# A change to a kernel

A Trainium2 kernel in raw Bass. Each change is traced through the code before it is run; then its result is given, and at the end why.

## The inputs

From the reference program:

~~~python
kernel_name = 'mk_seq_postln_d1_jaxref_r4_38a46f'
~~~

The reference program's inputs, by name, type and shape:

~~~text
L0_attn_hidden_states: float32 [2, 2048, 256]
L0_attn_Wq: float32 [256, 1024]
L0_attn_Wk: float32 [256, 128]
L0_attn_Wv: float32 [256, 128]
L0_attn_Wo: float32 [512, 256]
L0_ffn_fast_b: float32 [16, 16]
L0_ffn_w_fc: float32 [1024, 256]
L0_ffn_w_proj: float32 [256, 1024]
L0_ffn_u: float32 [1024, 16]
L0_ffn_v: float32 [16, 256]
L0_ffn_gate: float32 []
~~~

## The kernel

This version passes the check below. Parts that the changes do not touch are left out, as marked.

~~~python
from contextlib import ExitStack
import numpy as np
import concourse.bass as bass
from concourse import mybir
F32 = mybir.dt.float32
F32R = mybir.dt.float32r
ALU = mybir.AluOpType
ACT = mybir.ActivationFunctionType
AX_X = mybir.AxisListType.X
P = 128
BATCH, SEQ, HID = 2, 2048, 256
HEADS, KVH, D = 8, 2, 64
ROT = D // 4
FFN, RANK = 1024, 16
EPS = 1e-5
CHUNK = 512
NCH = SEQ // CHUNK
PAIRS = HEADS // 2
UNITS = NCH * PAIRS
STEPS = SEQ // P
HC = HID // P
KEYCH = SEQ // CHUNK
TILES = CHUNK // P
PASSES = TILES * KEYCH
JT = FFN // P
STAGES = NCH + UNITS
RING = 4
SLOTS = 4
# ... lines 29 to 32 left out
PARTS = len(RECIP_CYCLES)
AHEAD = 3
PRIME = 4
def done(n):
    return n + PRIME
# ... lines 38 to 45 left out
def first(c, p):
    return isinstance(c, int) and c == 0 and p == 0
def exists(c, p, ahead):
    return not (isinstance(c, int) and c == NCH - 1 and p + ahead >= PAIRS)
def layer_kernel(nc, x, xT, wq, wk, wv, wo, fast_bT, w_fc, w_proj, uT, v_lr, gate, tables, ident_in, out):
    ctx = ExitStack()
    with ctx:
# ... lines 53 to 56 left out
        def sem(name):
            return ctx.enter_context(nc.semaphore(name))
        wqg_sb = sb("wqg_sb", [P, HC, 2 * HEADS * D])
        wk_sb = sb("wk_sb", [P, HC, P])
        wv_sb = sb("wv_sb", [P, HC, P])
        wo_sb = sb("wo_sb", [P, PAIRS, HID])
        wfcT = sb("wfcT", [P, HC, FFN])
        wpT = sb("wpT", [P, JT, HID], F32R)
        wp_scale = sb("wp_scale", [P, HID])
        ident = sb("ident", [P, P])
        ones = sb("ones", [P, D])
        gate_sb = sb("gate_sb", [P, 1])
        xT_sb = sb("xT_sb", [P, HC, SEQ])
        kab = sb("kab", [P, 2, KVH, SEQ], F32R)
        ka = kab[:, 0, :, :]
        kb = kab[:, 1, :, :]
        v_sb = sb("v_sb", [P, STEPS, P])
        qa = sb("qa", [P, PAIRS, 2, CHUNK], F32R)
        qb = sb("qb", [P, PAIRS, 2, CHUNK], F32R)
# ... lines 76 to 78 left out
        rot_sb = sb("rot_sb", [P, 2, CHUNK])
        high_sb = sb("high_sb", [P, 2, CHUNK], F32R)
        low_sb = sb("low_sb", [P, 2, CHUNK], F32R)
        probs = sb("probs", [P, RING, 2 * CHUNK])
# ... lines 83 to 99 left out
        high = [high_sb[:, i, :] for i in range(2)] + [acc_halves[:, i, 0, :].bitcast(F32R) for i in range(2)]
        low = [low_sb[:, i, :] for i in range(2)] + [acc_halves[:, i, 1, :].bitcast(F32R) for i in range(2)]
# ... lines 102 to 115 left out
        wfc_w = og[:, 4:8, :].rearrange("p a (b c) -> p (a b) c", c=HID)
        wp_nat = og[:, 8:12, :].rearrange("p (a b) c -> p a (b c)", a=HC)
        wp_w = og[:, 12:16, :].rearrange("p (a b) c -> p a (b c)", a=HC)
        spare = oge[:, :, :].rearrange("p a n -> p (a n)")
        uT_sb = spare[0:RANK, 0:FFN]
        v_lr_sb = spare[0:RANK, FFN:FFN + HID]
        bv_sb = spare[0:RANK, FFN + HID:FFN + 2 * HID]
        fbT_sb = maxp[0:RANK, 0, 0:RANK]
        sc = ps("sc", [P, 4, CHUNK])
        trio = ps("trio", [P, 3, CHUNK])
        ob = ps("ob", [P, CHUNK])
        mx = trio[:, 0:2, :]
# ... lines 128 to 144 stand in the diff
        y_stored = sem("y_stored")
        q_ready = sem("q_ready")
        v_ready = sem("v_ready")
# ... lines 148 to 157 left out
        ffn2_ready = sem("ffn2_ready")
# ... lines 159 to 163 left out
        q_copied = sem("q_copied")
        v_copied = sem("v_copied")
        rounded = [sem(f"rounded{i}") for i in range(SLOTS)]
# ... lines 167 to 171 left out
        relu_done = sem("relu_done")
# ... lines 173 to 183 left out
        res_done = sem("res_done")
        y2_done = sem("y2_done")
        y2_summed = sem("y2_summed")
        sq_split = sem("sq_split")
        var_ready = sem("var_ready")
        x1_done = sem("x1_done")
# ... lines 190 to 195 left out
        rope_step = [sem(f"rope_step{i}") for i in range(SLOTS)]
        low_done = [sem(f"low_done{i}") for i in range(SLOTS)]
        POOL_SEMS = [w_split, sum_a, og_step, squared, *rope_step, *low_done]
# ... lines 199 to 206 stand in the diff
            return FRONT[s][2], sum(f[2] == FRONT[s][2] for f in FRONT[:s])
        def behind(p, c):
            slot = (p + 1) % 2
            return slot, sum(f[2] == slot for f in FRONT) + c * (PAIRS // 2) + p // 2
        def uses(stage, b):
            return b * per_batch[stage[0]] + stage[1]
# ... lines 213 to 219 stand in the diff
            eng.wait_ge(tables_loaded[slot], 16 * (i + 1))
            eng.tensor_tensor(raw[slot], raw[slot], table[slot][:, 0, :], ALU.mult).then_inc(rope_step[slot], 1)
        def rope_sin(eng, stage, b):
            slot = stage[0]
            eng.tensor_tensor(rot[slot], rot[slot], table[slot][:, 1, :], ALU.mult).then_inc(rope_step[slot], 1)
        def rope_add(eng, stage, b):
            slot, i = stage[0], uses(stage, b)
            eng.wait_ge(rope_step[slot], done(3 * i + 2))
            eng.tensor_tensor(raw[slot], raw[slot], rot[slot], ALU.add).then_inc(rope_step[slot], 1)
        def rope_low(eng, stage, b):
            slot, i = stage[0], uses(stage, b)
            eng.wait_ge(rounded[slot], done(i + 1))
            eng.wait_ge(placed[slot], placed_before(stage, b))
            eng.tensor_tensor(low[slot], raw[slot], high[slot].bitcast(F32), ALU.subtract).then_inc(low_done[slot], 1)
        def add_exponentials(eng, ops, b, c, p, t, hd, summed, after=None):
            n = (b * UNITS + c * PAIRS + p) * STEPS + t
            cols = slice(hd * CHUNK, (hd + 1) * CHUNK)
            if after is not None and t >= 1:
                eng.wait_ge(after, done(n + 1))
            total, part = acc[:, p % 2, cols], probs[:, t % RING, cols]
            if t == 1:
                eng.wait_ge(probs_ready, done(2 * n + hd + 1))
                eng.wait_ge(den_ready, done(b * UNITS + c * PAIRS + p - 1))
                ops.tensor_tensor(total, probs[:, (t - 1) % RING, cols], part, ALU.add).then_inc(summed, 2)
            elif t > 1:
# ... lines 245 to 251 stand in the diff
        ROTARY_ROWS = slice(0, P, 4)
        block = ctx.enter_context(nc.Block())
        @block.sync
        def _(sp):
# ... lines 256 to 274 stand in the diff
                sp.dma_start(table[slot][rows], tables[rows, bass.ds(chunk, 1), :, :].rearrange("p a b n -> p (a b) n"))\
                  .then_inc(tables_loaded[slot], 16)
            def swap_rows(stage, number, b):
                slot = stage[0]
# ... lines 279 to 297 stand in the diff
            def step(b):
                def emit(c, p, y):
# ... lines 300 to 306 stand in the diff
                        place_max(b, c, p + 1)
# ... lines 308 to 344 stand in the diff
                    if c == 0:
                        sp.wait_ge(og_step, done(2 * UNITS * (b + 1)))
# ... lines 347 to 361 stand in the diff
                        load_residual(c + 2)
            sp.wait_ge(y_stored, 16 * (BATCH * NCH + 1))
        @block.tensor
# ... lines 365 to 411 stand in the diff
                nc.tensor.matmul(banks[:, 0, :], qa[0:D, pair, 0, queries], ka[0:D, pair // 2, keys],
                                 start=True, stop=True)
                return nc.tensor.matmul(banks[:, 1, :], qa[D:P, pair, 1, queries], kb[D:P, pair // 2, keys],
                                        start=True, stop=True)
# ... lines 416 to 423 stand in the diff
                pe.wait_ge(max8_done, done(b * UNITS + c * PAIRS + p + 1))
                nc.tensor.transpose(bank[0:2 * TILES, 0:P], max8[:, :], ident[:, :]).then_inc(mt_ready, 1)
            def scores(b, c, p, t, side_free=None):
# ... lines 427 to 432 stand in the diff
                for hd in range(2):
                    if t % 2 == 0 and hd == 1 and side_free is not None:
# ... lines 435 to 437 left out
                    bank = score_bank(t, hd)
# ... lines 439 to 532 left out
            def ffn_down(n, hidden_tiles):
                for j in hidden_tiles:
                    if j == 0:
                        pe.wait_ge(y2_done, done(n * TILES))
                    pe.wait_ge(sq_split, done(n * JT + j + 1))
                    for i in range(TILES):
                        bank = (ob if i < 2 else misc)[:, (i % 2) * HID:(i % 2 + 1) * HID]
                        for part in (sq_high, sq_low):
                            mm = nc.tensor.matmul(bank, part[:, j, i * P:(i + 1) * P], wpT[:, j, :],
                                                  start=(j == 0 and part is sq_high and i % 2 == 0),
# ... lines 543 to 589 stand in the diff
                denominators(b, NCH - 1, PAIRS - 1, misc)
# ... lines 591 to 596 left out
                for c in range(NCH):
# ... lines 598 to 603 left out
                        output_projection(first_n + c + 2, c + 2)
# ... lines 605 to 646 stand in the diff
                act.wait_ge(og_step, done(2 * unit))
                nc.scalar.copy(o_sb, ob[:, :]).then_inc(o_copied, 1)
            def exponential(b, c, p, t):
                n = (b * UNITS + c * PAIRS + p) * STEPS + t
                for hd in range(2):
                    act.wait_ge(scores_ready, done(2 * n + hd + 1))
# ... lines 653 to 656 left out
                    nc.scalar.activation(probs[:, t % RING, hd * CHUNK:(hd + 1) * CHUNK], score_bank(t, hd), ACT.Exp,
                                         scale=float(D) ** -0.5).then_inc(probs_ready, 1)
            def step(b):
                def emit(c, p, y):
# ... lines 661 to 664 left out
                    exponential(b, c, p, 2 * y + 1)
# ... lines 666 to 672 stand in the diff
                        nc.scalar.activation(e_sb, side, ACT.Exp, scale=-1.0)
                        nc.scalar.copy(g_sb, side).then_inc(gate_copied, 1)
# ... lines 675 to 688 left out
            def relu(n, j):
                act.wait_ge(sq_split, done(n * JT + j + 1 - len(relu_ring)))
                act.wait_ge(ffn1_ready, done(n * JT + j + 1))
                nc.scalar.activation(relu_ring[j % 4], mx[:, j % 2, :], ACT.Relu).then_inc(relu_done, 1)
            def round_square(n, j):
                if j == 0:
# ... lines 695 to 722 stand in the diff
                    h, cols = q // 2, slice(q % 2 * CHUNK, (q % 2 + 1) * CHUNK)
                    nc.scalar.copy(w_high[:, h, cols], wfcT[:, h, cols]).then_inc(w_rounded, 1)
# ... lines 725 to 727 left out
                for c in range(NCH):
# ... lines 729 to 737 left out
                    if c + 1 < NCH:
# ... lines 739 to 744 stand in the diff
            for s in POOL_SEMS:
                pool.sem_inc(s, PRIME)
# ... lines 747 to 756 left out
            def step(b):
                def emit(c, p, y):
# ... lines 759 to 768 left out
                    if y == 6 and not first(c, p):
                        gated(b, c, p - 1)
# ... lines 771 to 785 stand in the diff
                    pool.wait_ge(w_rounded, done(4 * b + q + 1))
                    nc.gpsimd.tensor_tensor(w_low[:, h, cols], wfcT[:, h, cols], w_high[:, h, cols].bitcast(F32),
# ... lines 788 to 790 left out
                with pool.Fori(0, NCH) as c:
                    n = b * NCH + c
                    for j in range(JT):
                        pool.wait_ge(relu_done, done(n * JT + j + 1))
                        square = relu_ring[j % 4]
                        nc.gpsimd.tensor_tensor(square, square, square, ALU.mult).then_inc(squared, 1)
        @block.vector
# ... lines 798 to 808 stand in the diff
                ins.then_inc(ln_chain, 1)
                dve.wait_ge(ln_chain, done(chain[0]))
            full, half, neg = scales[:, 0, :], scales[:, 1, :], scales[:, 2, :]
# ... lines 812 to 826 left out
            for j in range(JT):
                last = above_less_below(wfc_w[:, j, :], wfc_nat[:, j, :], j)
            link(last)
            dve.wait_ge(setup_pe, 2)
            for j in range(JT):
                last = nc.vector.scalar_tensor_tensor(
# ... lines 833 to 839 stand in the diff
                nc.vector.tensor_scalar(wp_scale[:, h * P:(h + 1) * P], ident[:, :],
                                        full[:, JT + h:JT + h + 1], None, ALU.mult)
            link(last)
            for h in range(HC):
                last = above_less_below(wp_w[:, h, :], wp_nat[:, h, :], JT + h)
            last.then_inc(setup_dve, 1)
# ... lines 846 to 860 left out
            def copy_max(b, c, p, bank):
                unit = b * UNITS + c * PAIRS + p
                dve.wait_ge(mt_ready, done(unit + 1))
                dve.wait_ge(m_placed, 16 * (unit + 1))
                nc.vector.tensor_scalar(mrow[:, :], bank[0:2 * TILES, 0:P], -1.0, None, ALU.mult)\
                  .then_inc(m_copied, 1)
# ... lines 867 to 946 left out
            def split_x1(n):
                dve.wait_ge(ffn1_ready, done(n * JT))
                for h in range(HC):
                    dve.wait_ge(x1t_copied, done(n * HC + h + 1))
                    nc.vector.tensor_tensor(x1_low[:, h, :], sc[:, h, :], x1_high[:, h, :].bitcast(F32),
                                            ALU.subtract).then_inc(x1t_split, 1)
            def split_square(n, j):
# ... lines 954 to 981 stand in the diff
                    reciprocal(b, NCH - 1, PAIRS - 1, q)
# ... lines 983 to 1001 left out
def raw_words(ap):
    return ap.bitcast(F32)
def head_order():
    half, rest = ROT // 2, list(range(ROT, D))
# ... lines 1006 to 1040 left out
~~~

## The check

Each version is built for the chip and then run in the instruction-level simulator with its race detector on. The run must end, and the outputs must be finite and agree with the reference within bounds. A version can fail by a data race, a semaphore race, a deadlock, NaN or inf, wrong values, a read of memory that it has not written, or a refusal by the build. The simulator fills memory that was never written with NaN and refuses most reads of bytes that still belong to an earlier tile.

## Change 1, to the kernel above

~~~diff
--- before.py
+++ after.py
@@ -128,17 +128,22 @@
         side = trio[:, 1, :]
         misc = trio[:, 2, :]
         wfc_loaded = sem("wfc_loaded")
-        ffn_loaded = sem("ffn_loaded")
+        wp_loaded = sem("wp_loaded")
+        small_loaded = sem("small_loaded")
+        k_loaded = sem("k_loaded")
+        q_loaded = sem("q_loaded")
         weights_loaded = sem("weights_loaded")
         setup_pe = sem("setup_pe")
         setup_act = sem("setup_act")
         setup_dve = sem("setup_dve")
         ones_set = sem("ones_set")
         kb_cleared = sem("kb_cleared")
+        late_cleared = sem("late_cleared")
         rot_cleared = sem("rot_cleared")
-        xT_loaded = sem("xT_loaded")
+        x_loaded = [sem(f"x_loaded{i}") for i in range(NCH)]
         tables_loaded = [sem(f"tables_loaded{i}") for i in range(SLOTS)]
         rot_placed = [sem(f"rot_placed{i}") for i in range(SLOTS)]
+        early = [sem(f"early{i}") for i in range(SLOTS)]
         placed = [sem(f"placed{i}") for i in range(SLOTS)]
         m_placed = sem("m_placed")
         xres_loaded = sem("xres_loaded")
@@ -199,8 +204,7 @@
         x_tiles = x.rearrange("(n i p) c -> p n i c", p=P, i=TILES)
         out_tiles = out.rearrange("(n i p) c -> p n i c", p=P, i=TILES)
         xT_v = xT.rearrange("(h p) t -> p h t", p=P)
-        FRONT = [("q", 0, 0, "dve"), ("k", 0, 1, "dve"), ("k", 1, 2, "pool"), ("k", 2, 3, "pool"),
-                 ("k", 3, 0, "pool"), ("q", 1, 1, "pool"), ("q", 2, 0, "pool")]
+        FRONT = [("k", 0, 0), ("q", 0, 1), ("k", 1, 2), ("k", 2, 3), ("k", 3, 0), ("q", 1, 1), ("q", 2, 0)]
         PRO = len(FRONT)
         per_batch = [sum(f[2] == slot for f in FRONT) + (UNITS - AHEAD + slot) // 2 * (slot < 2) for slot in range(SLOTS)]
         def front(s):
@@ -213,7 +217,30 @@
         def placed_before(stage, b, more=0):
             slot, local = stage
             local = local + more
-            return 96 * (1 + local + b * per_batch[slot])
+            return 64 * (1 + local + b * per_batch[slot])
+        def early_before(stage, b, more=0):
+            return 32 * (1 + stage[1] + more + b * per_batch[stage[0]])
+        def unit_stage(c, p):
+            if first(c, p):
+                return front(1)
+            return behind(p - AHEAD, c)
+        def k_early(n):
+            keys = slice(n * CHUNK, (n + 1) * CHUNK)
+            return [(high, 0, ka[0:D, 0, keys]), (high, 0, kb[D:P, 0, keys])]
+        def k_rest(n):
+            keys = slice(n * CHUNK, (n + 1) * CHUNK)
+            return [(low, 0, ka[D:P, 0, keys]), (high, 1, ka[0:D, 1, keys]),
+                    (low, 1, ka[D:P, 1, keys]), (high, 1, kb[D:P, 1, keys])]
+        def q_early(pair):
+            return [(high, 0, qa[0:D, pair, 0, :]), (high, 1, qa[D:P, pair, 1, :])]
+        def q_rest(pair):
+            return [(high, 0, qa[D:P, pair, 0, :]), (low, 0, qb[D:P, pair, 0, :]),
+                    (high, 1, qa[0:D, pair, 1, :]), (low, 1, qb[D:P, pair, 1, :])]
+        def place_early(eng, stage, b, targets):
+            slot = stage[0]
+            eng.wait_ge(rounded[slot], done(uses(stage, b) + 1))
+            for part, hd, dst in targets:
+                eng.dma_start(raw_words(dst), raw_words(part[slot][hd * D:(hd + 1) * D])).then_inc(early[slot], 16)
         def rope_cos(eng, stage, b):
             slot, i = stage[0], uses(stage, b)
             eng.wait_ge(rot_placed[slot], 32 * (i + 1))
@@ -245,7 +272,8 @@
                 eng.wait_ge(probs_ready, done(2 * n + hd + 1))
                 eng.wait_ge(summed, done(n))
                 ops.tensor_tensor(total, total, part, ALU.add).then_inc(summed, 1)
-        FRONT_BANKS = [misc, ob[:, :]]
+        FRONT_BANKS = [trio[:, 0, :], trio[:, 1, :], misc, ob[:, :], trio[:, 0, :], ob[:, :], trio[:, 0, :]]
+        V_BANKS = [trio[:, 1, :], misc]
         MAX_PAIRS = [sc[:, 0:2, :], sc[:, 2:4, :]]
         def score_bank(k, hd):
             return trio[:, (2 * (k % 2) + hd) % 3, :]
@@ -256,19 +284,17 @@
             sp.sem_inc(m_placed, 16)
             sp.sem_inc(y_stored, 16)
             for slot in range(SLOTS):
-                sp.sem_inc(placed[slot], 96)
+                sp.sem_inc(early[slot], 32)
+                sp.sem_inc(placed[slot], 64)
+            wq_v = wq.rearrange("(h p) n -> p h n", p=P)
+            def load_x(b, n):
+                cols = slice(n * CHUNK, (n + 1) * CHUNK)
+                sp.dma_start(xT_sb[:, :, cols], xT_v[:, :, b * SEQ + n * CHUNK:b * SEQ + (n + 1) * CHUNK])\
+                  .then_inc(x_loaded[n], 16)
+            sp.dma_start(wk_sb[:, :, :], wk.rearrange("(h p) n -> p h n", p=P)).then_inc(k_loaded, 16)
+            load_x(0, 0)
             sp.dma_start(wfc_nat, w_fc.rearrange("(j p) c -> p j c", p=P)).then_inc(wfc_loaded, 16)
-            for dst, src in (
-                    (fbT_sb, fast_bT), (v_lr_sb, v_lr), (gate_sb[:, :], gate), (uT_sb, uT), (ident[:, :], ident_in),
-                    (wp_nat, w_proj.rearrange("(h p) j -> p h j", p=P))):
-                sp.dma_start(dst, src).then_inc(ffn_loaded, 16)
-            sp.dma_start(xT_sb[:, :, :], xT_v[:, :, 0:SEQ]).then_inc(xT_loaded, 16)
-            for dst, src in (
-                    (wqg_sb[:, :, :], wq.rearrange("(h p) n -> p h n", p=P)),
-                    (wk_sb[:, :, :], wk.rearrange("(h p) n -> p h n", p=P)),
-                    (wv_sb[:, :, :], wv.rearrange("(h p) n -> p h n", p=P)),
-                    (wo_sb[:, :, :], wo.rearrange("(h p) n -> p h n", p=P))):
-                sp.dma_start(dst, src).then_inc(weights_loaded, 16)
+            sp.dma_start(wqg_sb[:, :, 0:P], wq_v[:, :, 0:P]).then_inc(q_loaded, 16)
             def load_tables(stage, b, chunk, rows=slice(None)):
                 slot = stage[0]
                 sp.wait_ge(low_done[slot], done(uses(stage, b)))
@@ -279,19 +305,12 @@
                 sp.wait_ge(q_copied, done(b * STAGES + number + 1))
                 for to, frm in ((0, 4), (4, 0)):
                     sp.dma_start(rot[slot][to::8], raw[slot][frm::8]).then_inc(rot_placed[slot], 16)
-            def place(stage, b, targets):
+            def place_rest(stage, b, targets):
                 slot = stage[0]
                 sp.wait_ge(low_done[slot], done(uses(stage, b) + 1))
                 for part, hd, dst in targets:
                     src = raw_words(part[slot][hd * D:(hd + 1) * D])
                     sp.dma_start(raw_words(dst), src).then_inc(placed[slot], 16)
-            def k_targets(n):
-                keys = slice(n * CHUNK, (n + 1) * CHUNK)
-                return [t for g in range(KVH) for t in (
-                    (high, g, ka[0:D, g, keys]), (low, g, ka[D:P, g, keys]), (high, g, kb[D:P, g, keys]))]
-            def q_targets(slot):
-                return [t for hd in range(2) for t in (
-                    (high, hd, qa[0:D, slot, hd, :]), (high, hd, qa[D:P, slot, hd, :]), (low, hd, qb[D:P, slot, hd, :]))]
             def place_max(b, c, p):
                 sp.wait_ge(m_copied, done(b * UNITS + c * PAIRS + p + 1))
                 sp.dma_start(raw_words(qb[0:1, p % PAIRS, :, :]), raw_words(mrow[:, :])).then_inc(m_placed, 16)
@@ -300,7 +319,8 @@
                     if y == 1 and has_q(c, p):
                         load_tables(behind(p, c), b, c + (p + AHEAD) // PAIRS, ROTARY_ROWS)
                     if y == 2 and behind_exists(c, p):
-                        place(behind(p - 1, c), b, q_targets((p - 1 + AHEAD) % PAIRS))
+                        place_early(sp, behind(p - 1, c), b, q_early((p - 1 + AHEAD) % PAIRS))
+                        place_rest(behind(p - 1, c), b, q_rest((p - 1 + AHEAD) % PAIRS))
                     if y == 2 and has_q(c, p):
                         swap_rows(behind(p, c), PRO + c * PAIRS + p, b)
                     if y == 6 and exists(c, p, 1):
@@ -308,37 +328,47 @@
                 return emit
             for slot in range(2):
                 load_tables((slot, 0), 0, 0)
-            with sp.Fori(0, BATCH) as b:
-                sp.wait_ge(ones_set, 4)
-                sp.wait_ge(y2_summed, done(b * NCH))
-                def front_tables(s):
-                    load_tables(front(s), b, FRONT[s][1] if FRONT[s][0] == "k" else 0,
-                                ROTARY_ROWS if FRONT[s][2] < 2 else slice(None))
-                def front_swap(s):
-                    swap_rows(front(s), s, b)
-                def front_place(s):
-                    what, n = FRONT[s][0:2]
-                    place(front(s), b, k_targets(n) if what == "k" else q_targets(n))
-                front_swap(0)
-                front_swap(1)
-                front_tables(2)
-                front_swap(2)
-                front_tables(3)
-                front_swap(3)
-                front_place(0)
-                front_place(1)
-                front_tables(4)
-                front_swap(4)
-                front_tables(5)
-                front_place(2)
-                front_swap(5)
-                front_place(3)
-                front_place(4)
-                front_tables(6)
-                front_swap(6)
-                front_place(5)
-                front_place(6)
+            for n in range(1, NCH):
+                load_x(0, n)
+            sp.dma_start(wqg_sb[:, :, P:2 * HEADS * D], wq_v[:, :, P:2 * HEADS * D]).then_inc(weights_loaded, 16)
+            def front_tables(s, b):
+                load_tables(front(s), b, FRONT[s][1] if FRONT[s][0] == "k" else 0,
+                            ROTARY_ROWS if FRONT[s][2] < 2 else slice(None))
+            def front_swap(s, b):
+                swap_rows(front(s), s, b)
+            def front_rest(s, b):
+                what, n = FRONT[s][0:2]
+                place_rest(front(s), b, k_rest(n) if what == "k" else q_rest(n))
+            def front_begin(b):
+                if b == 0:
+                    sp.wait_ge(rot_cleared, 1)
+                else:
+                    sp.wait_ge(x1_done, done(b * NCH * TILES))
+                    sp.wait_ge(res_done, done(b * NCH * TILES))
+                front_tables(2, b)
+                front_swap(0, b)
+                front_swap(1, b)
+                front_tables(3, b)
+                sp.wait_ge(late_cleared, b + 1)
+                front_swap(2, b)
+                front_swap(3, b)
+            front_begin(0)
+            for b in range(BATCH):
+                front_tables(4, b)
+                front_swap(4, b)
+                front_rest(0, b)
+                front_tables(5, b)
+                front_rest(1, b)
+                front_swap(5, b)
+                front_rest(2, b)
+                front_rest(3, b)
+                front_rest(4, b)
+                front_tables(6, b)
+                front_swap(6, b)
+                sp.wait_ge(ones_set, 3)
                 place_max(b, 0, 0)
+                front_rest(5, b)
+                front_rest(6, b)
                 attention_cycles(sp, step(b))
                 def load_residual(c):
                     n = b * NCH + c
@@ -347,15 +377,18 @@
                     sp.wait_ge(res_done, done(n * TILES))
                     sp.dma_start(xres, x_tiles[:, n, :, :]).then_inc(xres_loaded, 16)
                 load_residual(0)
-                with sp.If(b < BATCH - 1):
+                if b < BATCH - 1:
                     sp.wait_ge(gate_ready, done((b + 1) * UNITS))
-                    sp.dma_start(xT_sb[:, :, :], xT_v[:, :, SEQ:2 * SEQ]).then_inc(xT_loaded, 16)
+                    for n in range(NCH):
+                        load_x(b + 1, n)
                     for slot in range(2):
                         sp.dma_start(table[slot][ROTARY_ROWS], tables[ROTARY_ROWS, 0, :, :])\
                           .then_inc(tables_loaded[slot], 16)
                 load_residual(1)
                 for c in range(NCH):
                     n = b * NCH + c
+                    if c == NCH - 1 and b < BATCH - 1:
+                        front_begin(b + 1)
                     sp.wait_ge(post_done, done(n + 1))
                     sp.dma_start(out_tiles[:, n, :, :], yout).then_inc(y_stored, 16)
                     if c + 2 < NCH:
@@ -365,47 +398,64 @@
         def _(pe):
             for s in PE_SEMS:
                 pe.sem_inc(s, PRIME)
-            pe.wait_ge(ffn_loaded, 16 * 6)
-            nc.tensor.matmul(misc[0:RANK, 0:HID], fbT_sb, v_lr_sb, start=True, stop=True).then_inc(setup_pe, 1)
-            pe.wait_ge(setup_act, 1)
-            for j in range(JT):
-                mm = nc.tensor.matmul(sc[:, j // 2, (j % 2) * HID:(j % 2 + 1) * HID],
-                                      uT_sb[:, j * P:(j + 1) * P], bv_sb, start=True, stop=True)
-            mm.then_inc(setup_pe, 1)
-            pe.wait_ge(setup_dve, 1)
-            banks = [mx[:, 0, :], mx[:, 1, :], ob[:, :], misc]
-            for h in range(HC):
+            def setup_low_rank():
+                pe.wait_ge(small_loaded, 16 * 5)
+                nc.tensor.matmul(misc[0:RANK, 0:HID], fbT_sb, v_lr_sb, start=True, stop=True).then_inc(setup_pe, 1)
+                pe.wait_ge(setup_act, 1)
                 for j in range(JT):
-                    tr = nc.tensor.transpose(banks[2 * h + j // 4][:, (j % 4) * P:(j % 4 + 1) * P],
-                                             wfc_w[:, j, h * P:(h + 1) * P], ident[:, :])
-            tr.then_inc(setup_pe, 1)
-            pe.wait_ge(setup_dve, 2)
-            for j in range(JT):
+                    mm = nc.tensor.matmul(sc[:, j // 2, (j % 2) * HID:(j % 2 + 1) * HID],
+                                          uT_sb[:, j * P:(j + 1) * P], bv_sb, start=True, stop=True)
+                mm.then_inc(setup_pe, 1)
+            def setup_wfc_transposes():
+                pe.wait_ge(setup_dve, 1)
                 for h in range(HC):
-                    tr = nc.tensor.transpose(sc[:, j // 2, (j % 2) * HID + h * P:(j % 2) * HID + (h + 1) * P],
-                                             wp_w[:, h, j * P:(j + 1) * P], ident[:, :])
-            pe.wait_ge(setup_act, 2)
-            pe.wait_ge(ones_set, 4)
-            for i in range(2):
-                mm = nc.tensor.matmul(misc[i * D:(i + 1) * D, 0:HID], ones[:, :], wp_scale[:, :],
-                                      start=True, stop=True)
-            mm.then_inc(setup_pe, 1)
-            pe.wait_ge(setup_act, 3)
+                    for j in range(JT):
+                        tr = nc.tensor.transpose(sc[:, 2 * h + j // 4, (j % 4) * P:(j % 4 + 1) * P],
+                                                 wfc_w[:, j, h * P:(h + 1) * P], ident[:, :])
+                tr.then_inc(setup_pe, 1)
+            def setup_wp_transposes(half):
+                if half == 0:
+                    pe.wait_ge(setup_dve, 2)
+                    pe.wait_ge(q_copied, done(3))
+                else:
+                    pe.wait_ge(setup_act, 3)
+                for j in range(half * JT // 2, (half + 1) * JT // 2):
+                    for h in range(HC):
+                        at = (j % 2) * HID + h * P
+                        tr = nc.tensor.transpose(V_BANKS[j // 2 % 2][:, at:at + P],
+                                                 wp_w[:, h, j * P:(j + 1) * P], ident[:, :])
+                tr.then_inc(setup_pe, 1)
+            def setup_scale_row():
+                pe.wait_ge(q_copied, done(5))
+                for i in range(2):
+                    mm = nc.tensor.matmul(FRONT_BANKS[4][i * D:(i + 1) * D, 0:HID], ones[:, :], wp_scale[:, :],
+                                          start=True, stop=True)
+                mm.then_inc(setup_pe, 1)
             def project(w, col, chunk, semaphore, bank):
                 for h in range(HC):
                     mm = nc.tensor.matmul(bank, w[:, h, col:col + P],
                                           xT_sb[:, h, bass.ds(chunk * CHUNK, CHUNK)],
                                           start=(h == 0), stop=(h == HC - 1))
                 mm.then_inc(semaphore, 1)
-            def v_group(g, b):
-                if g >= 2:
+            def v_half(i, b):
+                g = i // 2
+                if i == 0:
+                    pe.wait_ge(weights_loaded, 16 * 3)
+                    pe.wait_ge(q_copied, done(b * STAGES + 2))
+                    if b == 0:
+                        pe.wait_ge(setup_act, 4)
+                if i == 2:
+                    pe.wait_ge(q_copied, done(b * STAGES + 3))
+                if i >= 4 and i % 2 == 0:
                     pe.wait_ge(v_copied, done(b * TILES + g - 1))
-                for i in range(TILES):
-                    tile = g * TILES + i
+                for k in range(i % 2 * 2, i % 2 * 2 + 2):
+                    tile = g * TILES + k
                     for h in range(HC):
-                        mm = nc.tensor.matmul(mx[:, g % 2, i * P:(i + 1) * P], xT_sb[:, h, tile * P:(tile + 1) * P],
+                        mm = nc.tensor.matmul(V_BANKS[g % 2][:, k * P:(k + 1) * P],
+                                              xT_sb[:, h, tile * P:(tile + 1) * P],
                                               wv_sb[:, h, :], start=(h == 0), stop=(h == HC - 1))
-                mm.then_inc(v_ready, 1)
+                if i % 2:
+                    mm.then_inc(v_ready, 1)
             def pass_of_two_heads(banks, pair, j):
                 queries = slice(j % TILES * P, (j % TILES + 1) * P)
                 keys = slice(j // TILES * CHUNK, (j // TILES + 1) * CHUNK)
@@ -416,8 +466,8 @@
             def row_max(b, c, p, j):
                 unit = b * UNITS + c * PAIRS + p
                 if j == 0 and not first(c, p):
-                    stage = behind(p - AHEAD, c)
-                    pe.wait_ge(placed[stage[0]], placed_before(stage, b, 1))
+                    stage = unit_stage(c, p)
+                    pe.wait_ge(early[stage[0]], early_before(stage, b, 1))
                 pe.wait_ge(maxed, done(unit * PASSES + j - 1))
                 pass_of_two_heads(MAX_PAIRS[j % 2], p % PAIRS, j).then_inc(max_ready, 1)
             def max_transpose(b, c, p, bank):
@@ -427,6 +477,8 @@
                 n = (b * UNITS + c * PAIRS + p) * STEPS + t
                 keys, kv = slice(t * P, (t + 1) * P), p % PAIRS // 2
                 if t == 0:
+                    stage = unit_stage(c, p)
+                    pe.wait_ge(placed[stage[0]], placed_before(stage, b, 1))
                     pe.wait_ge(m_placed, 16 * (b * UNITS + c * PAIRS + p + 2))
                 if t % 2 == 0:
                     pe.wait_ge(probs_ready, done(2 * n))
@@ -543,47 +595,93 @@
                                                   stop=(j == JT - 1 and part is sq_low and i % 2 == 1))
                         if j == JT - 1 and i % 2:
                             mm.then_inc(ffn2_ready, 1)
-            with pe.Fori(0, BATCH) as b:
-                pe.wait_ge(xT_loaded, 16 * (b + 1))
-                pe.wait_ge(y2_done, done(b * NCH * TILES))
-                pe.wait_ge(weights_loaded, 16 * 4)
-                def front_project(s):
-                    what, n = FRONT[s][0:2]
-                    if s >= 2:
-                        pe.wait_ge(q_copied, done(b * STAGES + s - 1))
-                    if what == "k":
-                        project(wk_sb, 0, n, q_ready, FRONT_BANKS[s % 2])
+            def front_project(s, b):
+                what, n = FRONT[s][0:2]
+                if s == 0 and b >= 1:
+                    pe.wait_ge(relu_done, done(b * NCH * JT))
+                if s == 2 and b >= 1:
+                    pe.wait_ge(y2_done, done(b * NCH * TILES))
+                if s == 6 and b == 0:
+                    pe.wait_ge(setup_act, 5)
+                if s >= 4:
+                    pe.wait_ge(q_copied, done(b * STAGES + (0, 0, 0, 0, 1, 4, 5)[s]))
+                if what == "k":
+                    pe.wait_ge(x_loaded[n], 16 * (b + 1))
+                    pe.wait_ge(k_loaded, 16)
+                    project(wk_sb, 0, n, q_ready, FRONT_BANKS[s])
+                else:
+                    if n == 0:
+                        pe.wait_ge(q_loaded, 16)
                     else:
-                        project(wqg_sb, n * P, 0, q_ready, FRONT_BANKS[s % 2])
+                        pe.wait_ge(weights_loaded, 16 * 3)
+                    project(wqg_sb, n * P, 0, q_ready, FRONT_BANKS[s])
+            for b in range(BATCH):
+                if b == 0:
+                    front_project(0, b)
+                    front_project(1, b)
+                    setup_low_rank()
+                front_project(2, b)
+                front_project(3, b)
+                if b == 0:
+                    setup_wfc_transposes()
+                front_project(4, b)
+                if b == 0:
+                    pe.wait_ge(setup_act, 2)
                 def front_pair(p, i):
                     pe.wait_ge(maxed, done((b * UNITS + p) * PASSES + (i - 1 if p or i else 0)))
                     pass_of_two_heads(MAX_PAIRS[i % 2], p, i).then_inc(max_ready, 1)
-                def front_maxima(n):
-                    s = [f[0:2] for f in FRONT].index(("k", n))
-                    if n == 0:
-                        pe.wait_ge(placed[0], placed_before(front(0), b, 1))
-                    pe.wait_ge(placed[FRONT[s][2]], placed_before(front(s), b, 1))
-                    for i in range(TILES * n, TILES * (n + 1)):
-                        front_pair(0, i)
-                for s in range(PRO - 1):
-                    front_project(s)
-                v_group(0, b)
-                v_group(1, b)
+                def front_maxima(i):
+                    if i == 0:
+                        pe.wait_ge(early[1], early_before(front(1), b, 1))
+                    if i % TILES == 0:
+                        stage = front([f[0:2] for f in FRONT].index(("k", i // TILES)))
+                        pe.wait_ge(early[stage[0]], early_before(stage, b, 1))
+                    front_pair(0, i)
+                    front_pair(0, i + 1)
                 front_maxima(0)
-                v_group(2, b)
-                front_maxima(1)
-                v_group(3, b)
-                front_project(PRO - 1)
+                if b == 0:
+                    setup_wp_transposes(0)
+                else:
+                    v_half(0, b)
                 front_maxima(2)
-                front_maxima(3)
+                if b == 0:
+                    setup_wp_transposes(1)
+                    setup_scale_row()
+                else:
+                    v_half(1, b)
+                front_maxima(4)
+                if b == 0:
+                    v_half(0, b)
+                else:
+                    v_half(2, b)
+                front_maxima(6)
+                v_half(1 if b == 0 else 3, b)
+                front_maxima(8)
+                front_project(5, b)
+                front_maxima(10)
+                v_half(2 if b == 0 else 4, b)
+                front_maxima(12)
+                v_half(3 if b == 0 else 5, b)
+                front_maxima(14)
+                v_half(4 if b == 0 else 6, b)
                 stage = front(5)
-                pe.wait_ge(placed[stage[0]], placed_before(stage, b, 1))
+                pe.wait_ge(early[stage[0]], early_before(stage, b, 1))
                 for i in range(2):
                     front_pair(1, i)
-                pe.wait_ge(q_copied, done(b * STAGES + PRO))
-                max_transpose(b, 0, 0, misc)
+                pe.wait_ge(q_copied, done(b * STAGES + 6))
+                max_transpose(b, 0, 0, ob[:, :])
                 for i in range(2, LEAD):
                     front_pair(1, i)
+                if b == 0:
+                    v_half(5, b)
+                    v_half(6, b)
+                v_half(7, b)
+                front_project(6, b)
+                for slot in range(SLOTS):
+                    stage = front([0, 1, 2, 3][slot]) if slot else front(4)
+                    pe.wait_ge(placed[slot], placed_before(stage, b, 1))
+                pe.wait_ge(ones_set, 3)
+                pe.wait_ge(q_copied, done(b * STAGES + PRO))
                 pe.wait_ge(v_copied, done((b + 1) * TILES))
                 attention_cycles(pe, step(b))
                 pe.wait_ge(gate_copied, done((b + 1) * UNITS))
@@ -605,42 +703,55 @@
                     ffn_down(first_n + c, range(JT - 2))
                     if c + 1 < NCH:
                         x1_transposes(first_n + c + 1, x1s[(c + 1) % 2], (first_n + min(c + 3, NCH)) * HC)
+                    if c == NCH - 1 and b < BATCH - 1:
+                        front_project(0, b + 1)
+                        front_project(1, b + 1)
                     ffn_down(first_n + c, range(JT - 2, JT))
         @block.scalar
         def _(act):
             for s in ACT_SEMS:
                 act.sem_inc(s, PRIME)
-            act.wait_ge(setup_pe, 1)
-            nc.scalar.activation(bv_sb, misc[0:RANK, 0:HID], ACT.Copy, scale=gate_sb[0:RANK, 0:1]).then_inc(setup_act, 1)
-            act.wait_ge(setup_pe, 3)
-            for h in range(HC):
-                for q, bank in enumerate(([mx[:, 0, :], mx[:, 1, :]], [ob[:, :], misc])[h]):
-                    last = nc.scalar.copy(wfcT[:, h, q * CHUNK:(q + 1) * CHUNK], bank)
-            last.then_inc(setup_act, 1)
-            act.wait_ge(setup_pe, 4)
-            for q in range(4):
-                nc.scalar.copy(wpT[:, 2 * q:2 * q + 2, :], sc[:, q, :].rearrange("p (a c) -> p a c", a=2))
-            last = nc.scalar.copy(wp_scale[:, :], misc[:, 0:HID])
-            last.then_inc(setup_act, 1)
-            def copy_stage(stage, number, b, in_front=False):
+            act.dma_start(fbT_sb, fast_bT).then_inc(small_loaded, 16)
+            for dst, src in ((v_lr_sb, v_lr), (gate_sb[:, :], gate), (uT_sb, uT), (ident[:, :], ident_in)):
+                act.dma_start(dst, src).then_inc(small_loaded, 16)
+            act.dma_start(wp_nat, w_proj.rearrange("(h p) j -> p h j", p=P)).then_inc(wp_loaded, 16)
+            act.dma_start(wv_sb[:, :, :], wv.rearrange("(h p) n -> p h n", p=P)).then_inc(weights_loaded, 16)
+            act.dma_start(wo_sb[:, :, :], wo.rearrange("(h p) n -> p h n", p=P)).then_inc(weights_loaded, 16)
+            def setup_gate():
+                act.wait_ge(small_loaded, 16 * 5)
+                act.wait_ge(setup_pe, 1)
+                nc.scalar.activation(bv_sb, misc[0:RANK, 0:HID], ACT.Copy, scale=gate_sb[0:RANK, 0:1])\
+                  .then_inc(setup_act, 1)
+            def setup_wfc_copies():
+                act.wait_ge(setup_pe, 3)
+                for h in range(HC):
+                    for q in range(2):
+                        last = nc.scalar.copy(wfcT[:, h, q * CHUNK:(q + 1) * CHUNK], sc[:, 2 * h + q, :])
+                last.then_inc(setup_act, 1)
+            def setup_wp_copies(half):
+                act.wait_ge(setup_pe, 4 + half)
+                for q in range(2):
+                    j = 4 * half + 2 * q
+                    last = nc.scalar.copy(wpT[:, j:j + 2, :], V_BANKS[q].rearrange("p (a c) -> p a c", a=2))
+                last.then_inc(setup_act, 1)
+            def setup_scale_copy():
+                act.wait_ge(setup_pe, 6)
+                nc.scalar.copy(wp_scale[:, :], FRONT_BANKS[4][:, 0:HID]).then_inc(setup_act, 1)
+            def copy_stage(stage, number, b, bank):
                 slot = stage[0]
-                if slot >= 2:
-                    act.wait_ge(rot_cleared, b + 1)
                 act.wait_ge(q_ready, done(b * STAGES + number + 1))
                 act.wait_ge(low_done[slot], done(uses(stage, b)))
-                bank = FRONT_BANKS[number % 2] if in_front else side
                 nc.scalar.copy(raw[slot], bank).then_inc(q_copied, 1)
             def round_stage(stage, b):
                 slot = stage[0]
-                if slot >= 2:
-                    act.wait_ge(y_stored, 16 * (NCH * b + 1))
                 act.wait_ge(rope_step[slot], done(3 * uses(stage, b) + 3))
+                act.wait_ge(early[slot], early_before(stage, b))
                 act.wait_ge(placed[slot], placed_before(stage, b))
                 nc.scalar.copy(high[slot], raw[slot]).then_inc(rounded[slot], 1)
             def copy_v(g, b):
                 act.wait_ge(v_ready, done(b * TILES + g + 1))
                 nc.scalar.copy(v_sb[:, g * TILES:(g + 1) * TILES, :],
-                               mx[:, g % 2, :].rearrange("p (a c) -> p a c", a=TILES)).then_inc(v_copied, 1)
+                               V_BANKS[g % 2].rearrange("p (a c) -> p a c", a=TILES)).then_inc(v_copied, 1)
             def copy_o(b, c, p):
                 unit = b * UNITS + c * PAIRS + p
                 act.wait_ge(pv_done, done((unit + 1) * STEPS))
@@ -666,7 +777,7 @@
                     if y == 0 and behind_exists(c, p):
                         round_stage(behind(p - 1, c), b)
                     if y == 2 and has_q(c, p):
-                        copy_stage(behind(p, c), PRO + c * PAIRS + p, b)
+                        copy_stage(behind(p, c), PRO + c * PAIRS + p, b, side)
                     if y == 7:
                         act.wait_ge(gate_ready, done(unit + 1))
                         act.wait_ge(og_step, done(2 * unit))
@@ -695,28 +806,56 @@
                     act.wait_ge(ffn2_ready, done(2 * n))
                 act.wait_ge(squared, done(n * JT + j + 1))
                 nc.scalar.copy(sq_high[:, j, :], relu_ring[j % 4]).then_inc(sq_rounded, 1)
-            with act.Fori(0, BATCH) as b:
-                act.wait_ge(y2_summed, done(b * NCH))
-                def front_copy(s):
-                    copy_stage(front(s), s, b, True)
-                def front_round(s):
-                    round_stage(front(s), b)
-                for s in range(SLOTS):
-                    front_copy(s)
-                front_round(0)
-                front_copy(4)
-                front_round(1)
-                copy_v(0, b)
-                copy_v(1, b)
-                front_copy(5)
-                front_round(2)
-                front_round(3)
-                front_round(4)
-                copy_v(2, b)
-                front_copy(6)
+            def front_copy(s, b):
+                if b >= 1 and s == 0:
+                    act.wait_ge(sq_split, done(b * NCH * JT))
+                if b >= 1 and s == 2:
+                    act.wait_ge(y2_summed, done(b * NCH - 1))
+                copy_stage(front(s), s, b, FRONT_BANKS[s])
+            def front_round(s, b):
+                what, n = FRONT[s][0:2]
+                if b >= 1 and s == 1:
+                    act.wait_ge(ffn2_ready, done(2 * b * NCH))
+                if b >= 1 and s == 2:
+                    act.wait_ge(res_done, done(b * NCH * TILES))
+                if s == 3:
+                    act.wait_ge(y_stored, 16 * (NCH * b + 1))
+                round_stage(front(s), b)
+                place_early(act, front(s), b, k_early(n) if what == "k" else q_early(n))
+            for b in range(BATCH):
+                if b == 0:
+                    front_copy(0, b)
+                    front_copy(1, b)
+                    setup_gate()
+                front_copy(2, b)
+                front_copy(3, b)
+                front_round(0, b)
+                if b == 0:
+                    setup_wfc_copies()
+                front_round(1, b)
+                if b == 0:
+                    setup_wp_copies(0)
+                front_copy(4, b)
+                if b == 0:
+                    setup_wp_copies(1)
+                    setup_scale_copy()
+                else:
+                    copy_v(0, b)
+                front_round(2, b)
+                if b >= 1:
+                    copy_v(1, b)
+                front_round(3, b)
+                if b == 0:
+                    copy_v(0, b)
+                front_copy(5, b)
+                front_round(4, b)
+                copy_v(1 if b == 0 else 2, b)
+                front_round(5, b)
+                if b == 0:
+                    copy_v(2, b)
+                front_copy(6, b)
                 copy_v(3, b)
-                front_round(5)
-                front_round(6)
+                front_round(6, b)
                 attention_cycles(act, step(b))
                 copy_o(b, NCH - 1, PAIRS - 1)
                 for q in range(4):
@@ -739,6 +878,9 @@
                         deviation(2 * n + 1)
                     if c + 2 < NCH:
                         copy_attention(n + 2)
+                if b < BATCH - 1:
+                    front_copy(0, b + 1)
+                    front_copy(1, b + 1)
                 deviation(2 * (b + 1) * NCH - 1)
         @block.gpsimd
         def _(pool):
@@ -771,15 +913,34 @@
                     if y == 7 and has_q(c, p):
                         rope_add(nc.gpsimd, behind(p, c), b)
                 return emit
+            nc.gpsimd.memset(kb[0:D, :, :].bitcast(F32), 0.0).then_inc(kb_cleared, 1)
             nc.gpsimd.memset(qb[0:D, :, :, :].bitcast(F32), 0.0).then_inc(ones_set, 1)
-            with pool.Fori(0, BATCH) as b:
-                pool.wait_ge(y_stored, 16 * (NCH * b + 1))
-                for s in range(PRO):
-                    if FRONT[s][3] == "pool":
-                        rope_cos(nc.gpsimd, front(s), b)
-                        rope_sin(nc.gpsimd, front(s), b)
-                        rope_add(nc.gpsimd, front(s), b)
-                        rope_low(nc.gpsimd, front(s), b)
+            pool.wait_ge(kb_cleared, 1)
+            nc.gpsimd.memset(kb[0:1, :, :].bitcast(F32), 1.0).then_inc(ones_set, 1)
+            def front_rope(s, b):
+                rope_cos(nc.gpsimd, front(s), b)
+                rope_sin(nc.gpsimd, front(s), b)
+                rope_add(nc.gpsimd, front(s), b)
+            def front_low(s, b):
+                rope_low(nc.gpsimd, front(s), b)
+            for b in range(BATCH):
+                front_rope(0, b)
+                if b >= 1:
+                    pool.wait_ge(y2_summed, done(b * NCH))
+                    nc.gpsimd.memset(probs[:, 3, :], 0.0).then_inc(late_cleared, 1)
+                front_rope(1, b)
+                front_rope(2, b)
+                front_low(0, b)
+                front_rope(3, b)
+                front_low(1, b)
+                front_rope(4, b)
+                front_low(2, b)
+                front_low(3, b)
+                front_rope(5, b)
+                front_low(4, b)
+                front_low(5, b)
+                front_rope(6, b)
+                front_low(6, b)
                 attention_cycles(pool, step(b))
                 for q in range(4):
                     h, cols = q // 2, slice(q % 2 * CHUNK, (q % 2 + 1) * CHUNK)
@@ -798,11 +959,9 @@
         def _(dve):
             for s in DVE_SEMS:
                 dve.sem_inc(s, PRIME)
-            nc.vector.memset(kb[0:D, :, :].bitcast(F32), 0.0).then_inc(kb_cleared, 1)
-            dve.wait_ge(kb_cleared, 1)
-            nc.vector.memset(kb[0:1, :, :].bitcast(F32), 1.0).then_inc(ones_set, 1)
-            nc.vector.memset(rot_sb[:, :, :], 0.0).then_inc(ones_set, 1)
+            nc.vector.memset(rot_sb[:, :, :], 0.0).then_inc(rot_cleared, 1)
             nc.vector.memset(ones[:, :], 1.0).then_inc(ones_set, 1)
+            nc.vector.memset(probs[:, 3, :], 0.0).then_inc(late_cleared, 1)
             chain = [0]
             def link(ins):
                 chain[0] += 1
@@ -833,7 +992,8 @@
                     out=wfc_w[:, j, :], in0=wfc_w[:, j, :], scalar=full[:, j:j + 1],
                     in1=sc[:, j // 2, (j % 2) * HID:(j % 2 + 1) * HID], op0=ALU.mult, op1=ALU.add)
             last.then_inc(setup_dve, 1)
-            dve.wait_ge(ffn_loaded, 16 * 6)
+            dve.wait_ge(wp_loaded, 16)
+            dve.wait_ge(small_loaded, 16 * 5)
             thresholds(slice(JT, JT + HC), wp_nat, FFN)
             for h in range(HC):
                 last = below(wp_w[:, h, :], wp_nat[:, h, :], JT + h)
@@ -954,28 +1114,19 @@
                 dve.wait_ge(sq_rounded, done(n * JT + j + 1))
                 nc.vector.tensor_tensor(sq_low[:, j, :], relu_ring[j % 4], sq_high[:, j, :].bitcast(F32),
                                         ALU.subtract).then_inc(sq_split, 1)
-            with dve.Fori(0, BATCH) as b:
-                nc.vector.memset(probs[:, 3, :], 0.0).then_inc(rot_cleared, 1)
+            for b in range(BATCH):
                 def front_reduce(p, i):
                     if i == 0:
                         dve.wait_ge(max8_done, done(b * UNITS + p - 1))
                     dve.wait_ge(max_ready, done((b * UNITS + p) * PASSES + i + 1))
                     nc.vector.tensor_reduce(two_columns(p, i), MAX_PAIRS[i % 2], AX_X, ALU.max).then_inc(maxed, 1)
-                for s in range(PRO):
-                    if FRONT[s][3] == "dve":
-                        rope_cos(nc.vector, front(s), b)
-                        rope_sin(nc.vector, front(s), b)
-                        rope_add(nc.vector, front(s), b)
-                        if FRONT[s][2] >= 2:
-                            dve.wait_ge(y_stored, 16 * (NCH * b + 1))
-                        rope_low(nc.vector, front(s), b)
                 for i in range(PASSES):
                     front_reduce(0, i)
                 final_max(b, 0, 0)
                 for i in range(LEAD):
                     front_reduce(1, i)
                     if i == 0:
-                        copy_max(b, 0, 0, misc)
+                        copy_max(b, 0, 0, ob[:, :])
                 attention_cycles(dve, step(b))
                 fold_denominator(b, NCH - 1, PAIRS - 1, misc)
                 for q in range(PARTS):
~~~

### Trace

1. Hunks in order.
- Semaphores: `ffn_loaded` splits into `wp_loaded`/`small_loaded`; `xT_loaded` becomes four `x_loaded`; `k_loaded`, `q_loaded`, `late_cleared` and `early[4]` are new.
- `FRONT` is reordered, k0 in slot 0 and q0 in slot 1. Placement splits into early (2 DMAs, 32) and rest (4 DMAs, 64).
- `FRONT_BANKS` is redefined and `V_BANKS` is new.
- SP: loads split, front restructured, `front_begin(b+1)` hoisted into the last post chunk.
- PE: setup interleaved with the front, V in halves, `early` and `placed` waits.
- ACT: loads on its own queue, setup copies interleaved, early placement.
- Pool: all rope work and the kb clear. DVE: front rope removed. `Fori` over b becomes Python `range`.

2. Setup counters. `setup_pe`: low rank 1 and 2, wfc 3, wp halves 4 and 5, scale 6; ACT waits 1, 3, `4 + half`, 6. `setup_act`: gate 1, wfc 2, wp 3 and 4, scale 5; PE waits 1, 2, 3, 4, 5 at the matching points. `ones_set` has ones, qb and the kb row, which is 3, and all waits ask 3. `small_loaded` gets five DMAs, 80. `weights_loaded` gets one from SP and two from ACT, 48. All agree.

3. PSUM banks at b=0. s=0,1,2,3 use trio0, trio1, misc, ob. Does s=2 overwrite misc while ACT reads the low-rank result? `setup_low_rank` waits `setup_act` 1 before s=2. `setup_wp_transposes(0)` writes trio1 and misc after `q_copied` done(3). Half 1 waits `setup_act` 3, V waits 4. s=4 (trio0) waits one copy, s=5 (ob) four, s=6 (trio0) five plus `setup_act` 5, after the scale row. sc: low rank, then wfc transposes after `setup_dve` 1, then maxima after `setup_act` 2. Each rewrite has a consumer wait.

4. `max_transpose(..., ob)` waits for six copies, so s=5 has left ob. PV later rewrites ob; scores at t=0 wait `m_placed`, which follows `m_copied`, and so DVE's read. Score banks trio0..2 are freed by `q_copied` done(PRO) and `v_copied` done of all four. Ordered.

5. Is the scale row's `ones` read unordered now that its `ones_set` wait has gone? DVE writes `ones` before its setup chain. PE passed `setup_dve` 2 in `setup_wp_transposes(0)`, whose increment comes after `link` waits later on the same DVE stream. The Trainium skill describes ScalarE/VectorE queues as strict FIFO, and the signalled instruction is later. The read is covered.

6. Early/rest targets. k early: ka[0:D,0], kb[D:P,0]; k rest: the other four. q early: qa[0:D,.,0], qa[D:P,.,1]; rest: four. These are the old six each. The maxima read exactly the early rows for kv group 0. Pairs 2 and 3 need group 1 high rows from rest: before `attention_cycles` PE waits `placed` for front(1), front(2), front(3), front(4), which covers all k. `unit_stage(0,1)` = behind(-2,0) = slot 1, 2-1 = 1 = front(5); `unit_stage(0,2)` = slot 0, 3-1 = 2 = front(6). Right.

7. Two queues increment `early[slot]`. Could ACT and SP fill one wait together? `round_stage` waits `early_before(stage)` before rounding again, and each next placement waits `rounded`. Slot 0: 32, then 64 before s=4, 96 before s=6, and so on, so at most one stage is in flight. `placed` is SP only, and `rope_low` plus rounding wait the previous 64. No mixed fill.

8. Reuse of `high`: rounding waits both semaphores, so both DMA groups have read it. `low` waits `placed`. In the cycle, `place_early(sp, ...)` still starts from `rounded`, reached by ACT after earlier units' exponentials, so qa of unit p-2 is finished.

9. Deadlock at b=0. PE runs s=0,1, low rank, s=2,3, wfc, s=4, maxima. Maxima(0) needs `early` of slots 0 and 1, given by ACT rounds 0 and 1; ACT before them needs nothing later from PE than wfc (`setup_pe` 3, already issued). ACT wp copy 0 then follows maxima(0). Maxima(4) needs round 2, behind the scale copy, which PE issued earlier. Maxima(8) needs round 3. Copy 5 needs `front_project(5)`, issued after maxima(8); maxima(12) needs round 4, after copy 5. ACT copy_v(1) needs v_half(3), issued before the `early` wait for stage 5. Progress is possible.

10. Pool and SP at b=0. `front_tables(4)` needs low 0; Pool reaches it after rope 2, whose swap is in `front_begin`. Rope 4 then follows low 1. `front_rest(4)` needs low 4, after rope 5, whose swap 5 SP already issued. Swap 6 needs copy 6, after v_half(7) on PE; PE waits nothing from SP past swap 5 there. `place_max` then follows. No cycle.

11. b=1. SP enters `front_begin(1)` before storing chunk 3. Could that block? It needs copies 0..3 and `late_cleared` 2. Copies 0 and 1 come from ACT in the last chunk, after `relu_done` done(32) and `sq_split` done(32). Copies 2 and 3 need `y2_done` done(16) and `y2_summed` done(3); Pool's memset needs `y2_summed` done(4). Residual 3 was loaded at c=1 and chunk 2 stored at c=2, so nothing printed depends on the chunk 3 store except `front_round(3)`, which comes later. The V order at b=1 has v1 before maxima(4), v3 before maxima(8), v5 before the stage 5 wait, matching ACT. The producers of `y2_summed` are left out.

12. Table counts, slot 0: initial, s=4, s=6 and six cycle loads make 9 = `per_batch[0]`; slot 1 has 2+7 = 9. Slots 0 and 1 both begin with chunk 0, so swapping q0 and k0 is harmless. `x_loaded[n]` has one DMA per batch, and all four are waited before V.

13. xT for b=1 is loaded after `gate_ready` done(16), past the last xT read. `late_cleared` has two producers, but Pool's comes only after all of chunk 3 of batch 0, long after SP's wait of 1.

14. Aliases of raw, table and rot for slots 2 and 3 are left out. Formerly `front_tables(2)` came after setup through `front_swap(0)`; now it can run during setup. At b=1, `x1_done`, `res_done` and `y2_summed` guard them. An overlap with setup scratch cannot be shown: the printed scratch is in og, oge and maxp, and high/low 2 and 3 lie in acc. kb rows [0:D], cleared by Pool, are disjoint from the placed [D:P].

15. Weighing. No counter disagrees, no bank lacks a wait and no wait cycle appears. The riskiest new access is the batch-1 front copy and table traffic during batch 0's last chunk; `relu_done` done(32), `sq_split` done(32) and the `front_begin` waits are what close it. The remaining risk is a hidden alias, which would show as a data race. A pass is expected.

Verdict before the run: it passes the check (chance of passing: 72 in 100).

### Result

The version passed the check. It also gave the right result on a Trainium2 chip.

## Why change 1 passed

A near version deadlocked:

~~~text
DeadlockException: Deadlock detected!
simulate(): machine quiescent with 18 timeline(s) still parked — deadlock:
  core 0 I-10309: parked on SemWait { wait: SyncWait { sync_type: semaphore, id: 156, ant_name: Some("rounded2"), wait_mode: sem_ge_imm, wait_value: Some(5), wait_reg: None }, receive_overhead_ns: 8 }
  core 0 I-110: parked on SemWait { wait: SyncWait { sync_type: semaphore, id: 152, ant_name: Some("q_copied"), wait_mode: sem_ge_imm, wait_value: Some(10), wait_reg: None }, receive_overhead_ns: 0 }
[cut]
~~~

From that version to this one:

~~~diff
--- before.py
+++ after.py
@@ -427,7 +427,7 @@
                 tr.then_inc(setup_pe, 1)
             def setup_scale_row():
-                pe.wait_ge(setup_act, 4)
+                pe.wait_ge(q_copied, done(5))
                 for i in range(2):
-                    mm = nc.tensor.matmul(misc[i * D:(i + 1) * D, 0:HID], ones[:, :], wp_scale[:, :],
+                    mm = nc.tensor.matmul(FRONT_BANKS[4][i * D:(i + 1) * D, 0:HID], ones[:, :], wp_scale[:, :],
                                           start=True, stop=True)
                 mm.then_inc(setup_pe, 1)
@@ -447,6 +447,4 @@
                 if i == 2:
                     pe.wait_ge(q_copied, done(b * STAGES + 3))
-                    if b == 0:
-                        pe.wait_ge(setup_act, 5)
                 if i >= 4 and i % 2 == 0:
                     pe.wait_ge(v_copied, done(b * TILES + g - 1))
@@ -604,4 +602,6 @@
                 if s == 2 and b >= 1:
                     pe.wait_ge(y2_done, done(b * NCH * TILES))
+                if s == 6 and b == 0:
+                    pe.wait_ge(setup_act, 5)
                 if s >= 4:
                     pe.wait_ge(q_copied, done(b * STAGES + (0, 0, 0, 0, 1, 4, 5)[s]))
@@ -647,9 +647,9 @@
                 if b == 0:
                     setup_wp_transposes(1)
+                    setup_scale_row()
                 else:
                     v_half(1, b)
                 front_maxima(4)
                 if b == 0:
-                    setup_scale_row()
                     v_half(0, b)
                 else:
@@ -737,5 +737,5 @@
             def setup_scale_copy():
                 act.wait_ge(setup_pe, 6)
-                nc.scalar.copy(wp_scale[:, :], misc[:, 0:HID]).then_inc(setup_act, 1)
+                nc.scalar.copy(wp_scale[:, :], FRONT_BANKS[4][:, 0:HID]).then_inc(setup_act, 1)
             def copy_stage(stage, number, b, bank):
                 slot = stage[0]
@@ -846,9 +846,9 @@
                     copy_v(1, b)
                 front_round(3, b)
-                copy_v(0 if b == 0 else 2, b)
+                if b == 0:
+                    copy_v(0, b)
                 front_copy(5, b)
                 front_round(4, b)
-                if b == 0:
-                    copy_v(1, b)
+                copy_v(1 if b == 0 else 2, b)
                 front_round(5, b)
                 if b == 0:
~~~

The easiest break was a wait cycle between PE and ACT in batch 0. ACT runs `setup_scale_copy()`, which waits `setup_pe` 6, before `front_round(2, b)`. PE's `front_maxima(4)` waits for `early` of k1, which round 2 places. `setup_scale_row()` now stands before `front_maxima(4)`, so `setup_pe` reaches 6 first. Its own wait, `q_copied` done(5), is met by copy 4, which ACT issues earlier.

The near version called it after `front_maxima(4)`. PE then waited for round 2, and ACT waited for the scale row. The message fits: `rounded2` at 5 is done(1), so slot 2 was never rounded. `q_copied` at 10 is done(6), so copy 5, later on ACT, never ran; I-110 is likely SP's `front_swap(5, b)`. The old wait `setup_act` 4 could be met; the position was the fault.

The near version also had a second cycle, in batch 1, masked here and not run. `copy_v(2)` came before `front_copy(5)` and round 4. Its `v_half(5)` followed `front_maxima(12)`, which needs round 4. Now `copy_v(1 if b == 0 else 2, b)` follows round 4.

The rule comes from the code: each engine's list runs in order, so a signal must precede any wait that depends on it. The two printed waits fit the first cycle; the waits of PE and ACT themselves are not among the lines shown.

The trace in hindsight. The forecast was right. Step 9 decided it: "Maxima(4) needs round 2, behind the scale copy, which PE issued earlier". In batch 1, step 11's "matching ACT" holds because `copy_v(2)` now follows round 4 on ACT; v5's place on PE, before the stage 5 wait, is the same in the near version.

Step 11 is false in "nothing printed depends on the chunk 3 store except `front_round(3)`": the last SP wait, `y_stored` at 16 * 9 = 144, counts it too. It comes after batch 1, so no cycle follows.

Step 13 overstates in "only after all of chunk 3 of batch 0": SP waits `late_cleared` 2 in `front_begin(1)` before it stores chunk 3, so Pool's memset precedes that store. The memset waits `y2_summed` done(4), which is still long after SP's wait of 1, so the conclusion stands.

Step 8 (order of exponentials and rounding), the `y2_summed` producers in step 11, and step 14 (aliases of raw, table and rot) rested on left-out lines. The clean run settles these doubts for the simulator, and the chip result agreed.

To carry over. When setup work is interleaved with a pipeline on in-order engines, check for each blocking copy that its producer is issued before any wait that needs the work queued behind that copy. Repeat the check for every branch on the batch, since a first cycle hides a later one.
